# A change to a kernel

A Trainium2 kernel in Tile. Each change is traced through the code before it is run; then its result is given, and at the end why.

## The inputs

The reference program's inputs, by name, type and shape:

~~~text
x: float32 [3125, 256]
src: int32 [53125]
dst: int32 [53125]
edge_attr_8: float32 [53125, 8]
L0_gnn_Wq: float32 [256, 256]
L0_gnn_Wk: float32 [256, 256]
L0_gnn_Wv: float32 [256, 256]
L0_gnn_Wo: float32 [256, 256]
L0_ffn_sW1: float32 [256, 256]
L0_ffn_sb1: float32 [256]
L0_ffn_sW2: float32 [256, 128]
L0_ffn_sb2: float32 [128]
L0_ffn_sW3: float32 [128, 256]
L0_ffn_sb3: float32 [256]
L0_ffn_eW1: float32 [4, 256, 128]
L0_ffn_eb1: float32 [4, 128]
L0_ffn_eW2: float32 [4, 128, 64]
L0_ffn_eb2: float32 [4, 64]
L0_ffn_eW3: float32 [4, 64, 256]
L0_ffn_eb3: float32 [4, 256]
L0_ffn_gW: float32 [256, 4]
L0_ffn_gb: float32 [4]
L1_gnn_W_in: float32 [256, 256]
L1_gnn_b_in: float32 [256]
L1_gnn_W_agg: float32 [3, 256, 256]
L1_gnn_W_self: float32 [3, 256, 256]
L1_gnn_b_hid: float32 [3, 256]
L1_gnn_W_out: float32 [256, 256]
L1_gnn_b_out: float32 [256]
L1_ffn_Wr: float32 [256, 8]
L1_ffn_br: float32 [8]
L1_ffn_ln_g: float32 [8, 256]
L1_ffn_ln_b: float32 [8, 256]
L1_ffn_W1: float32 [8, 256, 1024]
L1_ffn_b1: float32 [8, 1024]
L1_ffn_W2: float32 [8, 1024, 256]
L1_ffn_b2: float32 [8, 256]
L2_gnn_W: float32 [256, 256]
L2_gnn_b: float32 [256]
L2_ffn_Wr: float32 [256, 8]
L2_ffn_br: float32 [8]
L2_ffn_W1: float32 [8, 256, 256]
L2_ffn_b1: float32 [8, 256]
L2_ffn_g1: float32 [8, 256]
L2_ffn_be1: float32 [8, 256]
L2_ffn_m1: float32 [8, 256]
L2_ffn_v1: float32 [8, 256]
L2_ffn_W2: float32 [8, 256, 256]
L2_ffn_b2: float32 [8, 256]
L2_ffn_g2: float32 [8, 256]
L2_ffn_be2: float32 [8, 256]
L2_ffn_m2: float32 [8, 256]
L2_ffn_v2: float32 [8, 256]
L2_ffn_Wo: float32 [8, 256, 256]
L2_ffn_bo: float32 [8, 256]
L3_gnn_W_self: float32 [256, 256]
L3_gnn_W_neigh: float32 [256, 256]
L3_gnn_b: float32 [256]
L3_ffn_W_fx: float32 [256, 512]
L3_ffn_b_fx: float32 [512]
L3_ffn_W_x: float32 [256, 512]
L3_ffn_b_x: float32 [512]
L3_ffn_W_slice: float32 [64, 64]
L3_ffn_b_slice: float32 [64]
L3_ffn_W_q: float32 [64, 64]
L3_ffn_W_k: float32 [64, 64]
L3_ffn_W_v: float32 [64, 64]
L3_ffn_W_out: float32 [512, 256]
L3_ffn_b_out: float32 [256]
L3_ffn_temperature: float32 [1, 8, 1, 1]
~~~

## The kernel

This version passes the check below. Parts that the changes do not touch are left out, as marked.

~~~python
import math
from contextlib import ExitStack, contextmanager
import concourse.bass as bass
import concourse.tile as tile
from concourse import mybir
from concourse.bass import ds
from concourse.masks import make_identity
from concourse._compat import with_exitstack
F32 = mybir.dt.float32
F32R = mybir.dt.float32r
I32 = mybir.dt.int32
BF16 = mybir.dt.bfloat16
AF = mybir.ActivationFunctionType
ALU = mybir.AluOpType
AX = mybir.AxisListType
DVE = mybir.EngineType.DVE
PSUM = bass.MemoryType.PSUM
DRAM = bass.MemoryType.DRAM
N, D = 3125, 256
P, T = 125, 25
SPREAD = P // 16 * 16
E = 53125
J = E // P
CH = -(-E // 128) + T - 1
CB = CH // 4
S = CH * 128
W = 12
# ... lines 28 to 35 left out
GT = P // GN
G = T * GT
WC, PC = 18, 6
# ... lines 39 to 42 left out
BLK = 256
NB = (2 * N + 8 * (BLK - 1)) // BLK
LEAST = -(-2 * N // (2 * BLK)) * 2
EB = -(-N // BLK)
DX = D + 4
R_TOKEN, R_TOP, R_SECOND, R_FIRST = D, D + 1, D + 2, D + 3
ROWS = 1280
@with_exitstack
def gnn_ffn_kernel(ctx: ExitStack, tc: tile.TileContext, a, out: bass.AP):
    nc = tc.nc
    data_dep = mybir.DependencyInfo(mybir.DependencyClass.Sync, mybir.DependencyReason.DATA)
    const = ctx.enter_context(tc.tile_pool(name="const", bufs=1, reuse_waits="tile"))
    wpools, wsizes = [], []
    dram = ctx.enter_context(tc.tile_pool(name="dram", bufs=1, space=DRAM))
    ident = const.tile([128, 128], F32, name="ident")
    make_identity(nc, ident)
    iota = const.tile([128, CH], F32, name="iota")
    nc.gpsimd.iota(iota, pattern=[[1, CH]], base=0, channel_multiplier=0,
                   allow_small_or_imprecise_dtypes=True)
    ones = const.tile([128, 128], F32, name="ones")
    nc.vector.memset(ones, 1.0)
# ... lines 64 to 67 left out
    pcol = const.tile([128, 1], F32, name="pcol")
    nc.gpsimd.iota(pcol, pattern=[[0, 1]], base=0, channel_multiplier=1,
                   allow_small_or_imprecise_dtypes=True)
    later = const.tile([3, 2], F32, name="later")
    for k in range(2):
        nc.vector.tensor_scalar(later[:, k:k + 1], pcol[:3], k + 0.5, -1.0, ALU.is_gt, ALU.mult)
    ident_r = const.tile([P, P + 1], F32R, name="ident_r")
    nc.vector.tensor_copy(ident_r, ident[:P, :P + 1])
    x = const.tile([P, T, D], F32, name="x")
    def move(queue, to, of):
        queue.dma_start(to[:SPREAD], of[:SPREAD])
        return queue.dma_start(to[SPREAD:], of[SPREAD:])
# ... lines 80 to 87 stand in the diff
            with weights_of_pool(p, sizes):
                yield p
    @contextmanager
    def weights_of_pool(p, sizes):
        wpools.append(p)
        wsizes.append(sizes)
        yield
        wpools.pop()
# ... lines 96 to 98 left out
    def rows(*names):
        t = wpools[-1].tile([1, 16], F32, name="wrows", tag="wrows")
        got, at = [], 0
        for name in names:
# ... lines 103 to 105 left out
            got.append(t[:, at:at + n])
            at += n
        return got
    def bias_rows(*names):
# ... lines 110 to 112 left out
        got, at = [], 0
        for name in names:
            n = a[name].shape[-1]
            nc.scalar.dma_start(v[:, at:at + n], a[name].to_broadcast([3, n]))
            got.append(t[:, at:at + n])
            at += n
        for k in range(2):
            nc.vector.tensor_copy(h[:, :at], v[:, :at])
            nc.vector.scalar_tensor_tensor(v[:, :at], h[:, :at], later[:, k:k + 1], v[:, :at],
                                           ALU.mult, ALU.add)
        nc.vector.tensor_copy(t[:, :at], v[:, :at])
        return got
    def spread(name):
        n = a[name].shape[-1]
        t = wpools[-1].tile([P, 8], F32, name="wspread", tag="wspread")
        nc.scalar.dma_start(t[:, :n], a[name].to_broadcast([P, n]))
# ... lines 129 to 147 left out
    turn = [0]
    def evacuate(dst, src):
        turn[0] ^= 1
        if turn[0]:
# ... lines 152 to 154 left out
    def normalize(pool, dst, src, n, tag, scale=None):
        st = pool.tile([P, 4, 6], F32, name="st" + tag)
        mv = pool.tile([P, 4, 2], F32, name="mv" + tag)
        rs = pool.tile([P, 4], F32, name="rs" + tag)
        for i in range(n):
            nc.vector.bn_stats(st[:, i, :], src[:, i, :])
            nc.vector.bn_aggr(mv[:, i, :], st[:, i, :])
# ... lines 162 to 164 left out
        if scale is not None:
            nc.vector.tensor_mul(rs[:, :n], rs[:, :n], scale)
        for i in range(n):
            nc.vector.tensor_scalar(dst[:, i, :], src[:, i, :], mv[:, i, 0:1], rs[:, i:i + 1],
                                    ALU.subtract, ALU.mult)
# ... lines 170 to 176 left out
    def product(ps, terms, bias=None):
        last = len(terms) - 1
        if bias is not None:
            nc.tensor.matmul(ps, ones_h[:, :ps.shape[0]], bias, start=True, stop=False)
        for i, (l, r) in enumerate(terms):
            nc.tensor.matmul(ps, l, r, start=(bias is None and i == 0), stop=(i == last))
    def quotient(q, r, key, qi, off):
        nc.vector.tensor_scalar(qi, key, 1.0 / P, None, ALU.mult)
        nc.vector.tensor_copy(q, qi)
        for op, add in ((ALU.is_lt, ALU.subtract), (ALU.is_ge, ALU.add)):
            nc.vector.scalar_tensor_tensor(r, q, -float(P), key, ALU.mult, ALU.add)
# ... lines 188 to 204 stand in the diff
            o.rearrange("p n (d w) -> p n d w", w=2),
            columns[:, :m].rearrange("p (d w) -> p d w", w=2).unsqueeze(1).to_broadcast([p_, n, m // 2, 2]),
            idx.unsqueeze(2).to_broadcast([p_, n, m // 2, 2]), ALU.is_equal)
    def twice(v):
        return v.unsqueeze(2).to_broadcast([*v.shape, 2])
    def fan(ap):
        return ap.rearrange("p i q -> p (i q)")
# ... lines 212 to 215 left out
    flag = mid.tile([1, 1], I32, name="flag")
    ways = {}
    def chunk_tiles(pool):
        rec_c = pool.tile([128, 11, CH], F32, name="rec_c")
        back_c = pool.tile([128, 2, CH], F32, name="back_c")
        src_c = pool.tile([128, CH], I32, name="src_c")
        dst_c = pool.tile([128, CH], I32, name="dst_c")
        tile_c = pool.tile([1, CH], I32, name="tile_c")
        back_tile_c = pool.tile([1, CH], I32, name="back_tile_c")
# ... lines 225 to 227 left out
    def edge_pass(table, acc, pool, psum, way="forward", weighted=False, counted=False):
# ... lines 229 to 231 left out
        for c0 in range(0, CH, 8):
            _, at = nc.values_load_multi_w_load_instructions(
                tiles[0:1, c0:c0 + 8], engines=[DVE], min_val=0, max_val=T - 1,
                skip_runtime_bounds_check_because="a count of 24 comparisons lies in 0..24")
            for c in range(c0, c0 + 8):
                g = pool.tile([128, D], F32, name="g", bufs=8)
                nc.gpsimd.indirect_dma_start(
                    out=g, out_offset=None, in_=table,
                    in_offset=bass.IndirectOffsetOnAxis(ap=from_c[:, c:c + 1], axis=0))
                oh = pool.tile([128, P], F32, name="oh", bufs=4)
                nc.vector.tensor_scalar(oh, iota[:, :P], row_c[:, c:c + 1], None, ALU.is_equal)
                ps = psum.tile([P, 512], F32, name="agg", bufs=4)
                if weighted:
                    gw = pool.tile([128, D], F32, name="gw", bufs=4)
                    nc.vector.tensor_mul(
                        gw.rearrange("p (h d) -> p h d", h=H), g.rearrange("p (h d) -> p h d", h=H),
                        rec_c[:, 0:H, c].unsqueeze(2).to_broadcast([128, H, HD]))
                    nc.tensor.matmul(ps[:, :D], oh, gw, start=True, stop=True)
                    nc.tensor.matmul(ps[:, D:n], oh, rec_c[:, 0:H + 1, c], start=True, stop=True)
                else:
                    nc.tensor.matmul(ps[:, :D], oh, g, start=True, stop=True)
                    if counted:
                        nc.tensor.matmul(ps[:, D:n], oh, ones[:, 0:1], start=True, stop=True)
                to = acc[:, ds(at[c - c0], 1), :].rearrange("p a d -> p (a d)")
                nc.vector.tensor_add(to, to, ps[:, :n])
    def scatter(name, table, pos, rec, after=None):
        sent = []
        for j in range(J):
            st = nc.gpsimd.indirect_dma_start(
# ... lines 261 to 264 left out
            if after is not None:
                tc.add_manual_dep(st.ins, after.ins.name, data_dep, reason="after the fill")
            sent.append(st)
        return sent
    def loads_after(loads, sent):
        for ld in loads:
            for st in sent:
                tc.add_manual_dep(ld.ins, st.ins.name, data_dep, reason="all rows scattered")
    def rank(pool, psum, dig, nb, pos, before, zeros, tiles=None):
        cnt = pool.tile([P, nb], F32, name=f"cnt{nb}", bufs=1)
        for k in range(nb):
            junk = pool.tile([P, J], F32, name="junk", bufs=1)
            nc.vector.tensor_scalar(junk, dig, float(k), 0.0, ALU.is_equal, ALU.add,
                                    accum_out=cnt[:, k:k + 1])
            yield
        ps = psum.tile([128, 512], F32, name="tr")
        nc.tensor.matmul(ps[:P, 0:nb], before[:P, :P], cnt, start=True, stop=True)
        nc.tensor.matmul(ps[:P, 128:128 + nb], ones[:P, :P], cnt, start=True, stop=True)
        tot = pool.tile([P, nb], F32, name=f"tot{nb}", bufs=1)
        base = pool.tile([P, nb], F32, name=f"base{nb}", bufs=1)
        if tiles is not None:
            ti = pool.tile([P, nb], I32, name="ti", bufs=1)
            nc.vector.tensor_scalar(ti, ps[:P, 128:128 + nb], 127.0, None, ALU.add)
            nc.vector.tensor_scalar(ti, ti, 7, None, ALU.arith_shift_right)
            nc.vector.tensor_copy(tot, ti)
        else:
            nc.vector.tensor_copy(tot, ps[:P, 128:128 + nb])
        nc.vector.tensor_tensor_scan(base, tot, zeros[:, :nb], 0.0, ALU.add, ALU.add)
        nc.vector.tensor_sub(base, base, tot)
        if tiles is not None:
            tid = pool.tile([1, CH], F32, name="tid", bufs=1)
            nc.vector.memset(tid, 0.0)
            for t in range(1, T):
                nc.vector.scalar_tensor_tensor(tid, iota[0:1, :], base[0:1, t:t + 1], tid,
                                               ALU.is_ge, ALU.add)
            nc.vector.tensor_copy(tiles, tid)
            nc.vector.tensor_scalar(base, base, 128.0, None, ALU.mult)
        nc.vector.scalar_tensor_tensor(base, base, -1.0, ps[:P, 0:nb], ALU.add, ALU.add)
        for k in range(nb):
            oh = pool.tile([P, J], F32, name="eq", bufs=2)
            nc.vector.tensor_scalar(oh, dig, float(k), None, ALU.is_equal)
            run = pool.tile([P, J], F32, name="run", bufs=2)
            nc.vector.tensor_tensor_scan(run, oh, zeros[:, :J], base[:, k:k + 1], ALU.add, ALU.add)
            nc.vector.copy_predicated(pos, oh.bitcast(I32), run)
            yield
    def attention_sorted(both):
        rec_c, back_c = ways["rec"], ways["back_rec"]
        _, src_c, tile_c = ways["forward"]
        _, dst_c, back_tile_c = ways["backward"]
        q_d = dram.tile([N, D], F32, name="q_d")
        k_d = dram.tile([N, D], F32, name="k_d")
        v_d = dram.tile([N, D], F32, name="v_d")
        rec_a = dram.tile([E, W], F32, name="rec_a")
        rec_b = dram.tile([S, W], F32, name="rec_b")
        rec_d = dram.tile([S, W], F32, name="rec_d")
        rec_r = dram.tile([S, 2], F32, name="rec_r")
        wp = Packer()
        wqkv = wp.put(kk(a["wqkv"]), 128, (2, 768))
        wo = wp.put(kk(a["wo"]), 128, (2, D))
        with ExitStack() as es:
            sp = es.enter_context(tc.tile_pool(name="sort", bufs=1, reuse_waits="tile"))
            psum = es.enter_context(tc.tile_pool(name="ps_sort", bufs=2, space=PSUM, reuse_waits="tile"))
            before = sp.tile([128, 128], F32, name="before")
# ... lines 328 to 335 stand in the diff
            nc.sync.dma_start(dst_i, a["dst"].rearrange("(p j) -> p j", p=P))
            rec = sp.tile([P, J, W], F32, name="rec")
            key = sp.tile([P, J], F32, name="key")
            row = sp.tile([P, J], F32, name="row")
            til = sp.tile([P, J], F32, name="til")
            qi = sp.tile([P, J], I32, name="qi")
            off = sp.tile([P, J], F32, name="off")
            def split(nodes):
                nc.vector.tensor_copy(key, nodes)
                quotient(til, row, key, qi, off)
# ... lines 346 to 348 left out
            nc.scalar.copy(rec[:, :, F_ROW], row)
            nc.scalar.copy(rec[:, :, F_DST], key)
            with ExitStack() as e2:
# ... lines 352 to 354 left out
                for t0, n in GROUPS:
# ... lines 356 to 360 left out
                    for i in range(n):
# ... lines 362 to 365 left out
                        nc.scalar.activation(qkv[:, 0, i, :], p1[:, 0:D], AF.Copy,
                                             scale=float(HD) ** 0.5)
# ... lines 368 to 371 left out
            with ExitStack() as e2:
# ... lines 373 to 376 left out
                steps = rank(rp, psum, row, P, pos, before, zeros)
                done, total = 0, 2 * P
                JB = 85
                for j in range(J):
# ... lines 381 to 385 left out
                    nc.gpsimd.indirect_dma_start(
                        out=kt, out_offset=None, in_=k_d,
                        in_offset=bass.IndirectOffsetOnAxis(ap=src_i[:, j:j + 1], axis=0))
                    qt = gp.tile([P, D], F32, name="qt")
                    nc.gpsimd.indirect_dma_start(
                        out=qt, out_offset=None, in_=q_d,
                        in_offset=bass.IndirectOffsetOnAxis(ap=dst_i[:, j:j + 1], axis=0))
# ... lines 393 to 405 left out
            sent = scatter("sort_a", rec_a, qi, rec)
            fill = sp.tile([128, CH // 10, W], F32, name="fill")
# ... lines 408 to 412 left out
            with ExitStack() as e2:
                rp = e2.enter_context(tc.tile_pool(name="rank_b", bufs=2, reuse_waits="tile"))
                rec2 = rp.tile([P, J, W], F32, name="rec2", bufs=1)
                ld = nc.sync.dma_start(rec2, rec_a.rearrange("(p j) w -> p j w", p=P))
# ... lines 417 to 425 left out
                sent = scatter("sort_b", rec_b, posb, rec2)
                for st in sent:
                    for f in fills:
                        tc.add_manual_dep(st.ins, f.ins.name, data_dep, reason="after the fill")
# ... lines 430 to 447 left out
        with ExitStack() as es:
            fp = es.enter_context(tc.tile_pool(name="smax", bufs=1, reuse_waits="tile"))
            psum = es.enter_context(tc.tile_pool(name="ps_smax", bufs=2, space=PSUM, reuse_waits="tile"))
            pm = fp.tile([128, CH, W], F32, name="pm")
            ld = nc.sync.dma_start(pm, rec_b.rearrange("(p c) w -> p c w", p=128))
            loads_after([ld], sent)
            leap = fp.tile([128, CH + 1], F32, name="leap")
# ... lines 455 to 519 left out
        with ExitStack() as es:
            fp = es.enter_context(tc.tile_pool(name="turn", bufs=1, reuse_waits="tile"))
# ... lines 522 to 527 left out
            for b in range(4) if both else ():
                ld = nc.sync.dma_start(cr[:, b], rec_r[b * CB * 128:(b + 1) * CB * 128, :].rearrange(
# ... lines 530 to 560 left out
                at = ap.tile([128, 2, 4, P], F32, name="at")
# ... lines 562 to 566 left out
    def gates(pool, psum, lt, n, wg, bias, ne, top):
        ps = psum.tile([P, 512], F32, name="tr")
# ... lines 569 to 595 left out
        for e in range(ne):
            one = g[:, :, e:e + 1]
# ... lines 598 to 610 left out
        ps = psum.tile([128, 512], F32, name="tr")
# ... lines 612 to 630 left out
    class Experts0:
# ... lines 632 to 639 left out
        def step(self, ready):
# ... lines 641 to 714 left out
    def convolutions_by_edge():
# ... lines 716 to 720 left out
        b_in, b0, b1, b2, b_out = bias_rows("b_in", "b_hid0", "b_hid1", "b_hid2", "b_out")
        tables = [dram.tile([N, D], F32, name=f"h{l}_d") for l in range(3)]
        with ExitStack() as es:
# ... lines 724 to 741 left out
            for l, bias in enumerate((b0, b1, b2)):
# ... lines 743 to 754 left out
                    at = pool.tile([128, 2, 4, P], F32, name="at")
# ... lines 756 to 772 left out
    class Router:
        NE = 8
        def __init__(self, big, pool, psum):
            ne = self.NE
            self.pool, self.psum, self.sent, self.at = pool, psum, [], {}
            self.pos = [big.tile([P, T], I32, name=f"pos{s}") for s in range(2)]
            self.token = big.tile([P, T], F32, name="token")
# ... lines 780 to 788 stand in the diff
            self.b2 = pool.tile([ne, D], F32, name="r_b2", bufs=1)
            self.br = pool.tile([P, ne], F32, name="r_br", bufs=1)
            nc.scalar.dma_start(self.wr, kk(a["Wr1"]))
            nc.scalar.dma_start(self.b2, a["ex1_b2"])
            nc.scalar.dma_start(self.br, a["br1"].to_broadcast([P, ne]))
            self.before = pool.tile([P, P], F32, name="r_before", bufs=1)
            nc.vector.tensor_scalar(self.before, iota[:P, :P], pcol[:P], None, ALU.is_gt)
            self.start = pool.tile([P, ne], F32, name="r_start", bufs=1)
            nc.vector.tensor_scalar(self.start, iota[:P, :ne], float(EB * BLK), None, ALU.mult)
        def each(self, name, n):
            return self.pool.tile([P, 4, self.NE], F32, name="r_" + name)[:, :n, :]
        def normed(self, t0, n):
# ... lines 801 to 803 left out
            l2 = pool.tile([P, 4, DX], F32, name="r_l2", bufs=4)
            normalize(pool, l2[:, :, :D], ln, n, "rb")
            self.at[t0] = (ln, l2)
        def gated(self, t0, n):
            pool, psum, ne = self.pool, self.psum, self.NE
            ln, l2 = self.at[t0]
# ... lines 810 to 814 left out
            g, first, cmp_ = self.each("g", n), self.each("rank", n), self.each("cmp", n)
            red = pool.tile([P, 4], F32, name="r_red")[:, :n]
            def over(v, m=ne):
                return v.unsqueeze(2).to_broadcast([P, n, m])
            nc.vector.tensor_tensor(g, ps[:, :n * ne].rearrange("p (i e) -> p i e", e=ne),
                                    self.br.unsqueeze(1).to_broadcast([P, n, ne]), ALU.add)
            nc.vector.tensor_reduce(red, g, AX.X, ALU.max)
            nc.vector.tensor_sub(g, g, over(red))
            nc.scalar.activation(g, g, AF.Exp)
            nc.vector.tensor_reduce(red, g, AX.X, ALU.add)
# ... lines 825 to 827 left out
            for e in range(ne):
                v = g[:, :, e:e + 1]
                if e:
                    nc.vector.tensor_tensor(cmp_[:, :, :e], v.to_broadcast([P, n, e]), g[:, :, :e],
                                            ALU.is_gt)
                nc.vector.tensor_tensor(cmp_[:, :, e:], v.to_broadcast([P, n, ne - e]), g[:, :, e:],
                                        ALU.is_ge)
                nc.vector.tensor_add(first, first, cmp_)
            sel = self.each("sel", n)
            top, second = self.each("top", n), self.each("second", n)
            nc.vector.tensor_scalar(sel, first, 2.5, None, ALU.is_lt)
            nc.vector.tensor_scalar(top, first, 1.5, None, ALU.is_lt)
            nc.vector.tensor_sub(second, sel, top)
            nc.vector.tensor_mul(g, g, sel)
            nc.vector.tensor_reduce(red, g, AX.X, ALU.add)
            nc.vector.reciprocal(red, red)
            nc.vector.tensor_mul(g, g, over(red))
            run = self.each("run", n)
            for i in range(n):
                nc.vector.tensor_copy(run[:, i, :], self.count)
                nc.vector.tensor_add(self.count, self.count, sel[:, i, :])
            self.at[t0] = (l2, g, sel, run, (top, second))
        def placed(self, t0, n):
            pool, psum, ne = self.pool, self.psum, self.NE
            l2, g, sel, run, masks = self.at[t0]
            ps = psum.tile([P, 512], F32, name="tr")
            to = ps[:, :n * ne].rearrange("p (i e) -> p i e", e=ne)
            nc.tensor.matmul(ps[:, :n * ne], self.before, fan(sel), start=True, stop=False)
            nc.tensor.matmul(ps[:, :n * ne], ones[:P, :P], fan(run), start=False, stop=True)
            gt = turned_gates(pool, psum, g, n, ne)
            slot_, cmp_ = self.each("slot", n), self.each("cmp2", n)
            nc.vector.tensor_tensor(slot_, to, self.start.unsqueeze(1).to_broadcast([P, n, ne]), ALU.add)
            slots = pool.tile([P, 4], F32, name="r_slots")[:, :n]
            for s in range(2):
                nc.vector.tensor_mul(cmp_, slot_, masks[s])
                nc.vector.tensor_reduce(slots, cmp_, AX.X, ALU.add)
                nc.vector.tensor_copy(self.pos[s][:, t0:t0 + n], slots)
                nc.vector.tensor_mul(cmp_, g, masks[s])
                nc.vector.tensor_reduce(l2[:, :n, R_TOP + s], cmp_, AX.X, ALU.add)
            nc.vector.tensor_tensor(cmp_, masks[0], iota[:P, :ne].unsqueeze(1).to_broadcast([P, n, ne]),
                                    ALU.mult)
            nc.vector.tensor_reduce(l2[:, :n, R_FIRST], cmp_, AX.X, ALU.add)
            nc.vector.tensor_copy(l2[:, :n, R_TOKEN], self.token[:, t0:t0 + n])
# ... lines 871 to 882 stand in the diff
            gt = self.at[t0]
            for i in range(n):
                po = self.psum.tile([P, D], F32, name="po")
                product(po, [(gt[:, i, :], self.b2)])
                nc.vector.tensor_add(x[:, t0 + i, :], x[:, t0 + i, :], po)
            move(nc.sync, self.rows_of(t0, n), x[:, t0:t0 + n, :])
# ... lines 889 to 901 stand in the diff
            nc.vector.tensor_copy(ec[:, :, 12], iota[:, :ne])
            nc.vector.tensor_copy(ec[:, :, 0:2], cols[:, 0:16].rearrange("p (e c) -> p e c", e=ne))
            nc.vector.tensor_copy(ec[:, :, 2:4], cols[:, 16:32].rearrange("p (e c) -> p e c", e=ne))
            nc.vector.tensor_copy(ec[:, :, 4:12], cols[:, 32:96].rearrange("p (e c) -> p e c", e=ne))
            nc.scalar.dma_start(ec_d.rearrange("e p c -> p e c"), ec)
            with ExitStack() as e2:
                pool = e2.enter_context(tc.tile_pool(name="ex1g", bufs=2, reuse_waits="tile"))
                psum = e2.enter_context(tc.tile_pool(name="ps_ex1g", bufs=2, space=PSUM, reuse_waits="tile"))
                if route is None:
                    route = Router(big, pool, psum)
                    for t0, n in GROUPS:
# ... lines 913 to 964 stand in the diff
                w2 = wp.put(a["ex1_W2"][ds(e, 1)].rearrange("e (k p) n -> p (e k) n", p=128), 128,
                            (8, D))
                c = wp.put(ec_d[ds(e, 1)].rearrange("e p c -> p (e c)"), 128, (13,))
                to = pool.tile([128, R], I32, name="to", bufs=3)
                one, two = (pool.tile([128, R], F32, name=v) for v in ("one", "two"))
                nc.vector.tensor_scalar(one, xs[:, :, R_TOKEN], 0.0, behind, ALU.is_equal, ALU.mult)
                nc.vector.scalar_tensor_tensor(to, xs[:, :, R_TOKEN], -1.0, one, ALU.add, ALU.add)
                gate = pool.tile([128, R], F32, name="gate", bufs=3)
                for w, col, op in ((one, R_TOP, ALU.is_equal), (two, R_SECOND, ALU.not_equal)):
                    nc.vector.scalar_tensor_tensor(w, xs[:, :, R_FIRST], c[:, 12:13], xs[:, :, col],
                                                   op, ALU.mult)
                nc.vector.tensor_add(gate, one, two)
                xe = pool.tile([128, 2, BLK], F32, name="xe")
                for k in range(2):
                    ps = psum.tile([128, 512], F32, name="tr")
                    for r in range(R):
                        nc.tensor.transpose(ps[:, r * 128:(r + 1) * 128],
                                            xs[:, r, k * 128:(k + 1) * 128], ident)
                    nc.vector.tensor_scalar(xe[:, k, :], ps[:, :BLK], c[:, k:k + 1],
                                            c[:, 2 + k:3 + k], ALU.mult, ALU.add)
                hid = pool.tile([128, 8, BLK], F32, name="hid")
                for m in range(8):
                    ps = psum.tile([128, 512], F32, name="hid_ps")
                    product(ps[:, :BLK], [(w1[:, k, m * 128:(m + 1) * 128], xe[:, k, :])
                                          for k in range(2)])
                    nc.scalar.activation(hid[:, m, :], ps[:, :BLK], AF.Gelu, bias=c[:, 4 + m:5 + m])
                ys = pool.tile([128, R, D], F32, name="ys")
                for r in range(R):
                    po = psum.tile([128, D], F32, name="po")
                    product(po, [(hid[:, m, r * 128:(r + 1) * 128], w2[:, m, :]) for m in range(8)])
                    nc.vector.tensor_scalar(ys[:, r, :], po, gate[:, r:r + 1], None, ALU.mult)
                    nc.gpsimd.indirect_dma_start(
                        out=x_d, in_=ys[:, r, :], in_offset=None, compute_op=ALU.add,
                        out_offset=bass.IndirectOffsetOnAxis(ap=to[:, r:r + 1], axis=0))
            for b0 in range(0, LEAST, 8):
                run(b0, min(8, LEAST - b0))
            def more(b):
                if b < NB:
                    with tc.If(total > b):
                        run(b, 2)
                        more(b + 2)
            total = nc.values_load(block_n[0:1, 0:1], min_val=LEAST, max_val=NB,
                                   skip_runtime_bounds_check_because="the lists fill so many blocks")
            more(LEAST)
            ahead()
            for g, (t0, n) in enumerate(GROUPS):
                move((nc.sync, nc.scalar)[g % 2], x[:, t0:t0 + n, :], route.rows_of(t0, n))
    def convolution2_by_edge():
        wp = Packer()
        w = wp.put(kk(a["W2g"]), 128, (2, D))
        table = dram.tile([N, D], F32, name="g_d")
        with ExitStack() as es:
# ... lines 1017 to 1020 left out
            nc.scalar.dma_start(bias, a["b2g"].to_broadcast([P, D]))
# ... lines 1022 to 1073 left out
    def experts2(v=None, gating=None):
        with ExitStack() as es:
            big = es.enter_context(tc.tile_pool(name="ex2", bufs=1, reuse_waits="tile"))
# ... lines 1077 to 1153 left out
                at = pool.tile([128, 2, 4, P], F32, name="at")
# ... lines 1155 to 1159 left out
    def slices(v=None):
        G = 64
# ... lines 1162 to 1169 left out
        with ExitStack() as es:
            big = es.enter_context(tc.tile_pool(name="slc", bufs=1, reuse_waits="tile"))
# ... lines 1172 to 1201 left out
            with ExitStack() as e2:
# ... lines 1203 to 1219 left out
                    ps = psum.tile([128, 512], F32, name="row")
# ... lines 1221 to 1230 left out
                ps = psum.tile([128, 512], F32, name="row")
# ... lines 1232 to 1248 left out
                        ps = psum.tile([P, 512], F32, name="row")
# ... lines 1250 to 1253 left out
                def gather(t, sw, row):
                    ps = psum.tile([128, 512], F32, name="tr")
                    for q in range(4):
                        two = sw[:, 2 * q:2 * q + 2, :].rearrange("p h g -> p (h g)")
# ... lines 1258 to 1260 left out
                behind = []
# ... lines 1262 to 1277 left out
            with ExitStack() as e2:
# ... lines 1279 to 1284 left out
                def each(f):
                    ps = psum.tile([128, 512], F32, name="s")
                    for h in range(H):
                        f(ps[:G, h * G:(h + 1) * G], slice(h * G, (h + 1) * G))
                    return ps
# ... lines 1290 to 1331 left out
    an_d = dram.tile([P, T, T * P], BF16, name="an_d")
    rows_d = dram.tile([3, N], F32, name="rows_d")
    INV_SRC, INV_DST, DIS = range(3)
    def attention(windows, experts):
# ... lines 1336 to 1341 left out
        with ExitStack() as es:
            big = es.enter_context(tc.tile_pool(name="att", bufs=1, reuse_waits="tile"))
# ... lines 1344 to 1355 left out
            def gathered(at):
                kv = rows_tile()
                for c in range(PC):
                    got = nc.gpsimd.indirect_dma_start(
                        out=kv[:, c, KO:], out_offset=None, in_=kv_d,
                        in_offset=bass.IndirectOffsetOnAxis(ap=src_i[:, at + c:at + c + 1], axis=0))
                    if len(under_way) > 2:
                        tc.add_manual_dep(got.ins, under_way[-3].ins.name, data_dep, reason="in turn")
# ... lines 1364 to 1373 left out
            last = (P - 1) * J
# ... lines 1375 to 1387 left out
            def begins():
# ... lines 1389 to 1405 left out
                step = pool.tile([1, WC], F32, name="step", bufs=1)
# ... lines 1407 to 1416 left out
            def fetched(table, b, n, name):
                w = pool.tile([WB, 128 * n], table.dtype, name=name, bufs=5 if n == 1 else 2)
                nc.gpsimd.indirect_dma_start(
                    out=w, out_offset=None, in_=table,
                    in_offset=bass.IndirectOffsetOnAxis(ap=at[:, b:b + 1], axis=0))
# ... lines 1422 to 1426 left out
            def edges_in():
# ... lines 1428 to 1434 left out
                base = pool.tile([128, T, WC], F32, name="base", bufs=1)
                nc.gpsimd.iota(base, pattern=[[P, T], [0, WC]], base=0, channel_multiplier=0,
                               allow_small_or_imprecise_dtypes=True)
# ... lines 1438 to 1549 left out
            def weighted(s):
                s.acc = psum.tile([P, 512], F32, name="acc", bufs=1)
                for p, kv in enumerate(s.kv):
# ... lines 1553 to 1556 left out
                    of = pool.tile([128, PC, P], F32, name="oh_f")
# ... lines 1558 to 1574 left out
                s.at = pool.tile([128, 2, P], F32, name="at")
# ... lines 1576 to 1584 left out
            for t in range(T + 1):
# ... lines 1586 to 1595 left out
                after = one_hot(t + 1) if t + 1 < T else None
# ... lines 1597 to 1632 left out
        ps = psum.tile([128, 512], F32, name="bk")
# ... lines 1634 to 1637 left out
    class Windows:
# ... lines 1639 to 1643 left out
        def next(self):
            next(self.steps, None)
        def all(self, first):
# ... lines 1647 to 1657 left out
            self.row = pool.tile([128, G, 2], BF16, name="row_h", bufs=1)
# ... lines 1659 to 1662 left out
            for t0 in range(0, T, n):
# ... lines 1664 to 1669 left out
                ptr = pool.tile([GT, n], I32, name="ptr", bufs=1)
                nc.vector.tensor_scalar(ptr, ps[:GT, 0:n], float(E - 128), None, ALU.min)
                nc.vector.tensor_scalar(over[:, t0:t0 + n], ps[:GT, 128:128 + n], 128.5, None, ALU.is_gt)
                nc.sync.dma_start(ptr_d.rearrange("(t g) -> g t", g=GT), ptr)
                at = pool.tile([P, 1], I32, name="win_p", bufs=1)
                nc.sync.dma_start(at, ptr_d.rearrange("(q o) -> q o", o=1))
                if t0 + n == T:
                    nc.vector.tensor_reduce(flags[:GT, 1:2], over, AX.X, ALU.add)
                yield
                got = []
                for k in ("src", "dst"):
                    w = pool.tile([P, 128], I32, name="win_" + k, bufs=1)
                    nc.gpsimd.indirect_dma_start(
                        out=w, out_offset=None, in_=a[k].rearrange("(e o) -> e o", o=1),
                        in_offset=bass.IndirectOffsetOnAxis(ap=at, axis=0))
                    got.append(w)
                yield
                ps = self.ps()
                for k, w in enumerate(got):
# ... lines 1689 to 1694 left out
                yield
                til, row, off, base = (small(v) for v in ("til", "row", "off", "base"))
                quotient(til, row, src_f, small("qi", I32), off)
                yield
                nc.vector.tensor_scalar(base, iota[:, :P], float(GN), float(t0 * P), ALU.mult, ALU.add)
                nc.vector.tensor_sub(dst_f, dst_f, base)
                nc.vector.tensor_scalar(off, dst_f, 0.0, None, ALU.is_ge)
                nc.vector.tensor_scalar(base, dst_f, float(GN), None, ALU.is_lt)
                nc.vector.tensor_mul(off, off, base)
                to = slice(t0 * GT, (t0 + n) * GT)
                nc.vector.tensor_copy(self.row[:, to], twice(row))
                nc.vector.scalar_tensor_tensor(base, til, 1.0, off, ALU.add, ALU.mult)
                nc.vector.tensor_scalar(self.tile[:, to], twice(base), -1.0, None, ALU.add)
                nc.vector.scalar_tensor_tensor(dst_f, til, float(GN), dst_f, ALU.mult, ALU.add)
                nc.vector.scalar_tensor_tensor(base, dst_f, 1.0, off, ALU.add, ALU.mult)
                nc.vector.tensor_scalar(self.column[:, to], twice(base), -1.0, None, ALU.add)
                yield
    def blocks(pool, psum, windows):
        iota_h = pool.tile([128, HC], BF16, name="iota_h", bufs=1)
        nc.vector.tensor_copy(iota_h, iota[:, :HC])
        windows.ps = lambda: psum.tile([128, 512], F32, name="bk")
        to_row(psum, pool, INV_DST, deg_inv)
        dis = pool.tile([P, T], F32, name="dis_b", bufs=1)
        nc.vector.tensor_scalar(dis, deg, 1.0, None, ALU.add)
        nc.scalar.activation(dis, dis, AF.Sqrt)
        nc.vector.reciprocal(dis, dis)
# ... lines 1721 to 1728 stand in the diff
            return o
        for t in range(T):
            windows.next()
            hr, hc, hs = hot("hr", row_h, t, HC), hot("hc", col_h, t, HC), hot("hs", til_h, t, T + 1)
            ab = pool.tile([P, T, GT, GN], BF16, name="ab")
            for g0 in range(0, GT, 4):
                n = min(4, GT - g0)
# ... lines 1736 to 1743 left out
            move(nc.sync, at_d[:, t, :], ab.rearrange("p s g d -> p (s g d)"))
            an = pool.tile([P, T * P], BF16, name="an")
            for s0 in range(0, T, 8):
                n = min(8, T - s0)
                ps = psum.tile([128, 1024], BF16, name="bk")
                for s in range(s0, s0 + n):
                    nc.tensor.transpose(ps[:P, (s - s0) * 128:(s - s0) * 128 + P],
# ... lines 1751 to 1759 stand in the diff
        nc.vector.reciprocal(inv, inv)
        to_row(psum, pool, INV_SRC, inv)
        fl = pool.tile([P, 1], F32, name="fl", bufs=1)
        nc.vector.tensor_reduce(fl, flags, AX.X, ALU.add)
        ps = psum.tile([128, 512], F32, name="bk")
        nc.tensor.matmul(ps[:1, 0:1], ones[:P, 0:1], fl, start=True, stop=True)
        fl1 = pool.tile([1, 1], F32, name="fl1", bufs=1)
        nc.vector.tensor_scalar(fl1, ps[:1, 0:1], 0.5, None, ALU.is_gt)
        nc.vector.tensor_copy(flag, fl1)
    def split_parts(pool, hp, v, n, bufs=None):
# ... lines 1770 to 1777 left out
    def fetch(pool, table, forward, g, m0):
        t0, n = GROUPS[g]
        c = n * P
        if forward:
            b = pool.tile([P, 4, MB, P], BF16, name="blk", bufs=3)
            move(nc.sync, b[:, :n], table[:, t0:t0 + n, m0 * P:(m0 + MB) * P].rearrange(
# ... lines 1784 to 1786 left out
        move(nc.sync, b[:, :, :c], table[:, m0:m0 + MB, t0 * P:t0 * P + c])
        return b[:, :, :c].rearrange("p m (i q) -> p i m q", i=n)
    def block_pass(pool, psum, hp, v, table, forward, ready, post, own=False, early=()):
        early = list(early)
        steps = [(g, m) for g in range(len(GROUPS)) for m in range(T)]
        part, cast = [None], {}
        def bring(i):
            g, m = steps[i]
            t0, n = GROUPS[g]
            if m % MB == 0:
                part[0] = early.pop(0) if early else fetch(pool, table, forward, g, m)
# ... lines 1798 to 1801 left out
            to = nc.scalar.copy if i % 2 else nc.vector.tensor_copy
            to(f[:, :n, :], part[0][:, :n, m % MB, :])
            if own and t0 <= m < t0 + n:
# ... lines 1805 to 1809 left out
        for i, (g, m) in enumerate(steps):
# ... lines 1811 to 1833 left out
        at = pool.tile([128, 2, 4 * P], F32, name="at", bufs=1)
# ... lines 1835 to 1837 left out
    def convolutions(big, bpool):
# ... lines 1839 to 1843 left out
        b_in, b0, b1, b2, b_out = bias_rows("b_in", "b_hid0", "b_hid1", "b_hid2", "b_out")
        with ExitStack() as es:
# ... lines 1846 to 1848 left out
            cpool = es.enter_context(tc.tile_pool(name="conv", bufs=2, reuse_waits="tile"))
            other = ExitStack()
            v = other.enter_context(tc.tile_pool(name="conv_v", bufs=1, reuse_waits="tile")).tile([P, T, D], F32, name="v")
            with ExitStack() as e2:
                pool = e2.enter_context(tc.tile_pool(name="conv_in", bufs=2, reuse_waits="tile"))
                for g, (t0, n) in enumerate(GROUPS):
                    own = (pool, cpool)[g % 2]
# ... lines 1856 to 1863 left out
            pool, route, behind, late = cpool, [], [], []
# ... lines 1865 to 1867 left out
            for l, bias in enumerate((b0, b1, b2)):
                def post(t0, n, agg, l=l, bias=bias):
                    if l == 2 and not route:
                        other.close()
                        rpool = es.enter_context(tc.tile_pool(name="route", bufs=2, reuse_waits="tile"))
# ... lines 1873 to 1908 left out
            route = route[0]
# ... lines 1910 to 1915 left out
    def convolution2(v, gpool, bpool, early):
        wp = Packer()
        w = wp.put(kk(a["W2g"]), 128, (2, D))
        gating, behind = Gating(gpool, v, wp), []
# ... lines 1920 to 1980 left out
    with weights("main"):
# ... lines 1982 to 1990 left out
        with ExitStack() as later_pools, ExitStack() as count_pools:
# ... lines 1992 to 1999 left out
            with tc.tile_pool(name="gates", bufs=2, reuse_waits="tile") as gpool:
# ... lines 2001 to 2004 left out
    raised = nc.values_load(flag[0:1, 0:1], min_val=0, max_val=1,
                            skip_runtime_bounds_check_because="a comparison gives 0 or 1")
# ... lines 2007 to 2014 left out
def layouts(i):
# ... lines 2016 to 2019 left out
    def row(v):
# ... lines 2021 to 2060 left out
~~~

## The check

Each version is built for the chip and then run in the instruction-level simulator with its race detector on. The run must end, and the outputs must be finite and agree with the reference within bounds. A version can fail by a data race, a semaphore race, a deadlock, NaN or inf, wrong values, a read of memory that it has not written, or a refusal by the build. The simulator fills memory that was never written with NaN and refuses most reads of bytes that still belong to an earlier tile. Tile gives a tile its slot at its first write; tiles of one tag take their slots in the order in which the code first writes them, while other ready work may be reordered; a deadlock over slots is found when the kernel is built.

## Change 1, to the kernel above

~~~diff
--- before.py
+++ after.py
@@ -80,8 +80,8 @@
     def load_x(groups, queue):
         for t0, n in groups:
             move(queue, x[:, t0:t0 + n, :], a["x"].rearrange("(t p) d -> p t d", p=P)[:, t0:t0 + n, :])
-    xs_d = dram.tile([(8 * EB + 1) * BLK, DX], F32, name="xs_d")
-    xs_fill = []
+    NOWHERE = 8 * EB * BLK
+    xs_d = dram.tile([NOWHERE + 128, DX], I32, name="xs_d")
     @contextmanager
     def weights(name, bufs=2, sizes=(SLOT, ROWS), side="left"):
         with tc.tile_pool(name="w" + name, bufs=bufs, side=side, reuse_waits="tile") as p:
@@ -188,17 +188,6 @@
             nc.vector.tensor_scalar(off, r, 0.0 if op == ALU.is_lt else float(P), None, op)
             nc.vector.tensor_tensor(q, q, off, add)
         nc.vector.scalar_tensor_tensor(r, q, -float(P), key, ALU.mult, ALU.add)
-    def clear_slots(pool, behind=lambda: None):
-        nothing = pool.tile([128, 3 * DX], F32, name="nothing", bufs=1)
-        nc.vector.memset(nothing, 0.0)
-        slots = xs_d.rearrange("(p a r) d -> a p (r d)", p=128, a=10).rearrange("a p (h w) -> a p h w", w=3 * DX)
-        xs_fill.clear()
-        for part in range(10):
-            st, other = nc.sync.dma_start(slots[part], nothing.unsqueeze(1).to_broadcast([128, 7, 3 * DX])), behind()
-            if other is not None:
-                tc.add_manual_dep(st.ins, other.ins.name, data_dep, reason="in turn")
-            xs_fill.append(st)
-            yield
     def one_hots(o, idx, columns):
         p_, n, m = o.shape
         nc.vector.tensor_tensor(
@@ -328,8 +317,6 @@
             nc.vector.tensor_scalar(before, iota[:, :128], pcol, None, ALU.is_gt)
             zeros = sp.tile([P, J], F32, name="zeros")
             nc.vector.memset(zeros, 0.0)
-            for _ in clear_slots(sp):
-                pass
             src_i = sp.tile([P, J], I32, name="src_i")
             dst_i = sp.tile([P, J], I32, name="dst_i")
             nc.sync.dma_start(src_i, a["src"].rearrange("(p j) -> p j", p=P))
@@ -780,9 +767,10 @@
             nc.gpsimd.iota(self.token, pattern=[[1, T]], base=1, channel_multiplier=T,
                            allow_small_or_imprecise_dtypes=True)
             self.x_d = dram.tile([N + 128, D], F32, name="x_d")
-            spare = big.tile([128, D], F32, name="spare")
+            spare = big.tile([128, DX], F32, name="spare")
             nc.vector.memset(spare, 0.0)
-            nc.scalar.dma_start(self.x_d[N:, :], spare)
+            nc.scalar.dma_start(self.x_d[N:, :], spare[:, :D])
+            nc.scalar.dma_start(xs_d[NOWHERE:, :], spare.bitcast(I32))
             self.count = big.tile([P, ne], F32, name="count")
             nc.vector.memset(self.count, 0.0)
             self.wr = pool.tile([128, 2, ne], F32, name="r_wr", bufs=1)
@@ -871,12 +859,10 @@
             for i in range(n):
                 for s in range(2):
                     st = nc.gpsimd.indirect_dma_start(
-                        out=xs_d, in_=l2[:, i, :], in_offset=None,
+                        out=xs_d, in_=l2[:, i, :].bitcast(I32), in_offset=None,
                         out_offset=bass.IndirectOffsetOnAxis(ap=self.pos[s][:, t0 + i:t0 + i + 1], axis=0))
                     tc.declare_no_dep(st.ins, group="tokens", reason="each row of its own")
                     tc.add_to_no_dep_group("tokens", st.ins)
-                    for f in xs_fill:
-                        tc.add_manual_dep(st.ins, f.ins.name, data_dep, reason="after the fill")
                     self.sent.append(st)
             self.at[t0] = gt
         def shifted(self, t0, n):
@@ -889,13 +875,13 @@
         def rows_of(self, t0, n):
             return self.x_d[:N, :].rearrange("(p t) d -> p t d", p=P)[:, t0:t0 + n, :]
     def experts1(route=None, ahead=lambda: None):
-        ne = 8
+        ne, R = 8, BLK // 128
         ec_d = dram.tile([ne, 128, 13], F32, name="ec_d")
         with ExitStack() as es:
             big = es.enter_context(tc.tile_pool(name="ex1", bufs=1, reuse_waits="tile"))
             block_e = big.tile([1, NB], I32, name="block_e")
-            block_i = big.tile([1, NB], I32, name="block_i")
             block_n = big.tile([1, 1], I32, name="block_n")
+            places = big.tile([128, NB, R], I32, name="places")
             cols = big.tile([128, 96], F32, name="cols")
             nc.scalar.dma_start(cols, a["cols1"])
             ec = big.tile([128, ne, 13], F32, name="ec")
@@ -913,52 +899,64 @@
                         for f in (route.normed, route.gated, route.placed, route.shifted):
                             f(t0, n)
                 ps = psum.tile([128, 512], F32, name="tr")
-                nc.tensor.matmul(ps[:P, 0:ne], ones[:P, :P], route.count, start=True, stop=True)
-                ti = pool.tile([P, ne], I32, name="ti", bufs=1)
-                nb = pool.tile([P, ne], F32, name="nb", bufs=1)
-                base = pool.tile([P, ne], F32, name="base", bufs=1)
-                nil = pool.tile([P, ne], F32, name="nil", bufs=1)
+                nc.tensor.matmul(ps[:, 0:ne], ones[:P, :], route.count, start=True, stop=True)
+                def each(name, dtype=F32):
+                    return pool.tile([128, ne], dtype, name=name, bufs=1)
+                ti, nb, base, nil = each("ti", I32), each("nb"), each("base"), each("nil")
                 nc.vector.memset(nil, 0.0)
-                nc.vector.tensor_scalar(ti, ps[:P, 0:ne], float(BLK - 1), None, ALU.add)
+                nc.vector.tensor_scalar(ti, ps[:, 0:ne], float(BLK - 1), None, ALU.add)
                 nc.vector.tensor_scalar(ti, ti, BLK.bit_length() - 1, None, ALU.arith_shift_right)
                 nc.vector.tensor_copy(nb, ti)
                 nc.vector.tensor_tensor_scan(base, nb, nil, 0.0, ALU.add, ALU.add)
-                leap = pool.tile([P, ne], F32, name="leap_e", bufs=1)
+                ge = pool.tile([128, ne - 1, NB], F32, name="ge", bufs=1)
+                step = pool.tile([128, ne - 1, NB], F32, name="step_e", bufs=1)
+                nc.vector.tensor_tensor(ge, iota[:, :NB].unsqueeze(1).to_broadcast([128, ne - 1, NB]),
+                                        base[:, :ne - 1].unsqueeze(2).to_broadcast([128, ne - 1, NB]), ALU.is_ge)
+                def over_blocks(name, by=None):
+                    to, of = pool.tile([128, NB], F32, name=name, bufs=1), ge
+                    if by is not None:
+                        nc.vector.tensor_tensor(step, ge, by.unsqueeze(2).to_broadcast([128, ne - 1, NB]), ALU.mult)
+                        of = step
+                    nc.vector.tensor_reduce(to, of.rearrange("p e b -> p b e"), AX.X, ALU.add)
+                    return to
+                nc.vector.tensor_copy(block_e, over_blocks("expert_b")[0:1, :])
+                nc.vector.tensor_scalar(block_n, base[0:1, ne - 1:ne], float(LEAST), None, ALU.max)
+                leap, end = each("leap_e"), each("end_e")
                 nc.vector.tensor_scalar(leap, nb, -1.0, float(EB), ALU.mult, ALU.add)
-                be = pool.tile([1, NB], F32, name="be", bufs=1)
-                bi = pool.tile([1, NB], F32, name="bi", bufs=1)
-                ge = pool.tile([1, NB], F32, name="ge", bufs=1)
-                nc.vector.memset(be, 0.0)
-                nc.vector.tensor_copy(bi, iota[0:1, :NB])
-                for e in range(1, ne):
-                    nc.vector.tensor_scalar(ge, iota[0:1, :NB], base[0:1, e - 1:e], None, ALU.is_ge)
-                    nc.vector.tensor_add(be, be, ge)
-                    nc.vector.scalar_tensor_tensor(bi, ge, leap[0:1, e - 1:e], bi, ALU.mult, ALU.add)
-                nc.vector.tensor_scalar(bi, bi, float(8 * EB), None, ALU.min)
-                nc.vector.tensor_copy(block_e, be)
-                nc.vector.tensor_scalar(block_n, base[0:1, ne - 1:ne], float(LEAST), None, ALU.max)
-                nc.vector.tensor_copy(block_i, bi)
+                nc.vector.tensor_sub(end, base, nb)
+                nc.vector.scalar_tensor_tensor(end, end, float(BLK), ps[:, 0:ne], ALU.mult, ALU.add)
+                at = over_blocks("place_b", leap[:, :ne - 1])
+                nc.vector.tensor_add(at, at, iota[:, :NB])
+                nc.vector.tensor_sub(leap[:, :ne - 1], end[:, 1:], end[:, :ne - 1])
+                left = over_blocks("left_b", leap[:, :ne - 1])
+                nc.vector.tensor_scalar(left, left, end[:, 0:1], None, ALU.add)
+                nc.vector.scalar_tensor_tensor(left, iota[:, :NB], -float(BLK), left, ALU.mult, ALU.add)
+                spare_row = pool.tile([128, 1], F32, name="spare_row", bufs=1)
+                nc.vector.tensor_scalar(spare_row, pcol, float(NOWHERE), None, ALU.add)
+                place = pool.tile([128, NB, R], F32, name="place", bufs=1)
+                used = pool.tile([128, NB, R], F32, name="used", bufs=1)
+                for r in range(R):
+                    nc.vector.tensor_scalar(used[:, :, r], left, float(-128 * r), pcol, ALU.add, ALU.is_gt)
+                    nc.vector.tensor_scalar(place[:, :, r], at, float(BLK), float(128 * r - NOWHERE),
+                                            ALU.mult, ALU.add)
+                nc.vector.tensor_mul(place, place, used)
+                nc.vector.tensor_scalar(places, place, spare_row, None, ALU.add)
             sent, x_d = route.sent, route.x_d
             behind = big.tile([128, 1], F32, name="behind")
             nc.vector.tensor_scalar(behind, pcol, N + 1.0, None, ALU.add)
             pool = es.enter_context(tc.tile_pool(name="ex1w", bufs=2, reuse_waits="tile"))
             psum = es.enter_context(tc.tile_pool(name="ps_ex1", bufs=2, space=PSUM, reuse_waits="tile"))
-            R = BLK // 128
             def run(b0, n):
                 _, at = nc.values_load_multi_w_load_instructions(
                     block_e[0:1, b0:b0 + n], engines=[mybir.EngineType.SP], min_val=0, max_val=ne - 1,
                     skip_runtime_bounds_check_because="a count of 7 comparisons lies in 0..7")
-                _, places = nc.values_load_multi_w_load_instructions(
-                    block_i[0:1, b0:b0 + n], engines=[mybir.EngineType.SP],
-                    min_val=0, max_val=8 * EB,
-                    skip_runtime_bounds_check_because="a minimum with the last block's place")
-                for e, place in zip(at, places):
-                    block(e, place)
-            def block(e, place):
+                for b, e in enumerate(at):
+                    block(b0 + b, e)
+            def block(b, e):
                 xs = pool.tile([128, R, DX], F32, name="xs", bufs=3)
-                ld = nc.sync.dma_start(xs, xs_d.rearrange("(b r p) d -> b p r d", p=128, r=R)[
-                    ds(place, 1)].rearrange("b p r d -> p (b r) d"))
-                loads_after([ld], sent)
+                loads_after([nc.gpsimd.indirect_dma_start(
+                    out=xs[:, r, :].bitcast(I32), out_offset=None, in_=xs_d,
+                    in_offset=bass.IndirectOffsetOnAxis(ap=places[:, b, r:r + 1], axis=0)) for r in range(R)], sent)
                 wp = Packer()
                 w1 = wp.put(a["ex1_W1"][ds(e, 1)].rearrange("e (k p) n -> p (e k) n", p=128), 128,
                             (2, 1024))
@@ -1721,8 +1719,6 @@
         to_row(psum, pool, DIS, dis)
         row_h, til_h, col_h = windows.row, windows.tile, windows.column
         ps_n = psum.tile([P, T], F32, name="bdeg", bufs=1)
-        stored = []
-        clear = clear_slots(pool, lambda: stored[-3])
         def hot(name, v, t, n):
             o = pool.tile([128, GT, n], BF16, name=name)
             one_hots(o, v[:, t * GT:(t + 1) * GT, :], iota_h)
@@ -1751,9 +1747,7 @@
                                         ab[:, s].rearrange("p g d -> p (g d)"), ident_h[:P, :P])
                 evacuate(an[:, s0 * P:(s0 + n) * P].rearrange("p (s r) -> p s r", s=n),
                          ps.rearrange("p (s r) -> p s r", s=8)[:P, :n, :P])
-            stored.append(move(nc.sync, an_d[:, t, :], an))
-            if t > 2 and t % 2 == 0:
-                next(clear, None)
+            move(nc.sync, an_d[:, t, :], an)
             yield
         inv = pool.tile([P, T], F32, name="inv_src", bufs=1)
         nc.vector.tensor_scalar(inv, ps_n, 1.0, None, ALU.max)
~~~

### Trace

1. Hunks in order.
- `xs_d` becomes `[NOWHERE + 128, DX]` I32 and `xs_fill` goes.
- `clear_slots` goes, with its call in `attention_sorted` and the `clear`/`stored` pair in `blocks`.
- `Router` widens `spare` to `[128, DX]` and adds a scalar-queue DMA into `xs_d[NOWHERE:, :]`.
- The scatter bitcasts `l2` and loses its manual edges to the fills.
- `experts1` drops `block_i`, adds `places` [128, NB, R], and computes the block tables on 128 partitions with new tags `step_e`, `end_e`, `expert_b`, `place_b`, `left_b`, `spare_row`, `place`, `used`.
- `run` loads only the expert register. `block(b, e)` gathers `xs` with two indirect DMAs on gpsimd.

2. Constants. `EB` = ceil(3125/256) = 13, so `NOWHERE` = 8·13·256 = 26624 and `xs_d` has 26752 rows. `NB` = 8290//256 = 32 and `LEAST` = 26. `R` = 2. `more` runs b = 26, 28, 30, so the last block is 31, and `places[:, 31, 1:2]` lies inside the tile. `run(24, 2)` is the last unconditional trip.

3. The matmul `ps[:, 0:ne], ones[:P, :], route.count` has K = 125, M = 128, N = 8. `ones` is [128, 128], so the stationary slice [125, 128] is written. All 128 output rows hold the expert totals; `start=True` overwrites. The later read `ps[:, 0:ne]` in `scalar_tensor_tensor` is the only PSUM tensor input of that instruction, the other being `end` in SBUF. This keeps to the one-PSUM-input rule that the Trainium skill gives for VectorE under "PSUM — Partial Sum Buffer".

4. `ge` is [128, 7, 32]: `iota[:, :NB]` broadcast over e, against `base[:, :7]` broadcast over b. The reduce reads "p e b -> p b e" along X and gives [128, 32]. The partition stays dim 0, so the access is legal. `expert_b` at b counts bases at or below b, which is 0..7, as before. `block_e` copies row 0 and casts to I32.

5. Place by hand, with counts 300, 0, 700, and the rest 5250 over five experts. nb = 2, 0, 3, ..., base = 2, 2, 5, .... `leap` = 13 − nb = 11, 13, 10, ....
- b = 0: the sum is 0, `at` = 0.
- b = 2: bases 2 and 2 give 24, so `at` = 26 = 2·13, the first block of expert 2.
- b = 4: `at` = 28, the third block of expert 2.
The scatter's start is `EB * BLK` per expert, so expert 2 starts at row 6656 = 26·256. The two agree.

6. Does overwriting `leap[:, :ne - 1]` spoil the place sum? `over_blocks("place_b", ...)` is written earlier and read `leap` through `step`; Tile orders the write after that read, and the second use of `step` after the first reduce. `end` is read only there, at two shifts.

7. Left. `end` = (base − nb)·256 + count: 300, 512, 512+700 = 1212. At b = 0 `left` = 300. At b = 1 it is 44. At b = 2 both ge are 1: 300 + 212 + 700 − 512 = 700. At b = 4 it is 188. Past the total, `left` = end_7 − 256·b is at most 0, since count_7 ≤ 256·nb_7. An empty last expert gives the same sign.

8. `used` for r is (left − 128r) > p. At b = 4: r = 0 gives all rows, r = 1 gives p < 60, together 188. `place` = at·256 + 128r − 26624, times `used`, plus p + 26624. Used rows become at·256 + 128r + p, unused ones 26624 + p, at most 26751. Every index is in bounds, and all values are integers far below 2^24, so the fp32 arithmetic and the I32 cast are exact. For blocks past the total, any value of `at` is multiplied by 0 while finite.

9. Is each used row written by the scatter? `self.before` holds m > k, so its product counts earlier partitions; `run` summed over partitions adds all earlier columns. Slots of one expert are thus 0..count−1 with no hole, and `count` sums the same `sel`. Each token has two selected experts and sends twice. The four extra columns R_TOKEN, R_TOP, R_SECOND and R_FIRST of `l2` are all written before the send. Unwritten NaN rows are therefore never indexed.

10. Spare rows: `memset(spare, 0.0)`, then the DMA with a bitcast; bits of 0.0 are integer 0, and source and destination are both 4-byte I32, so no cast arises on the scalar queue, where casts are not allowed. `self.x_d[N:, :]` receives `spare[:, :D]`, 256 columns, as before. In `block`, token 0 gives `one` = p + 3126, `to` = p + 3125, the spare rows of `x_d`; both gate columns are 0, so the gate is 0 and the added value is finite.

11. Who orders the spare write against a gather? The fills once had explicit edges, and those are gone. The new write goes to the tile `xs_d` on the scalar queue; the scatter names `out=xs_d` whole and the gather names `in_=xs_d` whole. Tile's history tracks RAW and WAW on the tile. `declare_no_dep` names the group "tokens", whose printed members are the scatters only; the spare DMA is not added to it. So the gather either meets the spare write directly, or meets a scatter that itself overlaps it. How the builder keeps the history behind a grouped write is not printed, which leaves some doubt. Scatter rows and spare rows are disjoint, so no data race exists between those two.

12. Gather against scatters: both are SWDGE, and the Trainium skill says under "DMA: Bandwidth & Descriptors" that one queue does not order a read after a write. `loads_after([... for r in range(R)], sent)` gives each of the two gathers a Sync edge on every scatter. That closes it, inside the `tc.If` bodies as well.

13. Operands. `used` takes an immediate and the pointer `pcol`, fp32 [128, 1]. `places` takes `spare_row`, written just before. All SBUF inputs start at partition 0. `xs[:, r, :].bitcast(I32)` is [128, 260] and matches a row of `xs_d`. `places` lives in `big`, so it outlives the closed `e2` pool; `place`, `used` and `spare_row` are last read inside it.

14. Slots and waits. `xs` keeps 3 buffers; block b+3's gathers wait for block b's readers, which need weights on other queues and nothing later on gpsimd. Block b's accumulating sends come after its own gathers in code order, so no cycle shows. Growth is about 2.3 KiB in `ex1g` and 272 bytes in `big`; `ex1w` opens after `ex1g` closes. `nothing` (3120 bytes) leaves `blocks`. The surrounding pools are left out, so no total can be formed.

15. Removed names: `xs_fill`, `clear_slots`, `block_i` and `stored` have no remaining use in printed lines. `next(clear, None)` is gone with its generator, and no semaphore wait stands on it.

16. Weighing. Index arithmetic, bounds, initialisation and operand rules close. The riskiest new access is the gather of rows 26624 + p, ordered after `nc.scalar.dma_start(xs_d[NOWHERE:, :], ...)` only by Tile's tracking of `xs_d`; that write to the same tile, outside the "tokens" group, is the line that closes it. If that failed, a data race would come first. The forecast is a pass.

Verdict before the run: it passes the check (chance of passing: 82 in 100).

### Result

The version passed the check. It also gave the right result on a Trainium2 chip.

## Why change 1 passed

A near version produced NaN or inf:

~~~text
NonfiniteError: xs_d_81 has 8060 nan elements, 12.109375%
~~~

From that version to this one (the hunks that bear on the fault; one other is left out):

~~~diff
--- before.py
+++ after.py
@@ -81,5 +81,6 @@
         for t0, n in groups:
             move(queue, x[:, t0:t0 + n, :], a["x"].rearrange("(t p) d -> p t d", p=P)[:, t0:t0 + n, :])
-    xs_d = dram.tile([(8 * EB + 1) * BLK, DX], F32, name="xs_d")
+    NOWHERE = 8 * EB * BLK
+    xs_d = dram.tile([NOWHERE + 128, DX], I32, name="xs_d")
     @contextmanager
     def weights(name, bufs=2, sizes=(SLOT, ROWS), side="left"):
@@ -767,7 +768,8 @@
                            allow_small_or_imprecise_dtypes=True)
             self.x_d = dram.tile([N + 128, D], F32, name="x_d")
-            spare = big.tile([128, D], F32, name="spare")
+            spare = big.tile([128, DX], F32, name="spare")
             nc.vector.memset(spare, 0.0)
-            nc.scalar.dma_start(self.x_d[N:, :], spare)
+            nc.scalar.dma_start(self.x_d[N:, :], spare[:, :D])
+            nc.scalar.dma_start(xs_d[NOWHERE:, :], spare.bitcast(I32))
             self.count = big.tile([P, ne], F32, name="count")
             nc.vector.memset(self.count, 0.0)
@@ -858,5 +860,5 @@
                 for s in range(2):
                     st = nc.gpsimd.indirect_dma_start(
-                        out=xs_d, in_=l2[:, i, :], in_offset=None,
+                        out=xs_d, in_=l2[:, i, :].bitcast(I32), in_offset=None,
                         out_offset=bass.IndirectOffsetOnAxis(ap=self.pos[s][:, t0 + i:t0 + i + 1], axis=0))
                     tc.declare_no_dep(st.ins, group="tokens", reason="each row of its own")
@@ -874,15 +876,11 @@
             return self.x_d[:N, :].rearrange("(p t) d -> p t d", p=P)[:, t0:t0 + n, :]
     def experts1(route=None, ahead=lambda: None):
-        ne = 8
+        ne, R = 8, BLK // 128
         ec_d = dram.tile([ne, 128, 13], F32, name="ec_d")
         with ExitStack() as es:
             big = es.enter_context(tc.tile_pool(name="ex1", bufs=1, reuse_waits="tile"))
             block_e = big.tile([1, NB], I32, name="block_e")
-            block_i = big.tile([1, NB], I32, name="block_i")
             block_n = big.tile([1, 1], I32, name="block_n")
-            left = big.tile([128, NB], F32, name="left")
-            slot_of = big.tile([128, BLK // 128], F32, name="slot_of")
-            nc.gpsimd.iota(slot_of, pattern=[[128, BLK // 128]], base=0, channel_multiplier=1,
-                           allow_small_or_imprecise_dtypes=True)
+            places = big.tile([128, NB, R], I32, name="places")
             cols = big.tile([128, 96], F32, name="cols")
             nc.scalar.dma_start(cols, a["cols1"])
@@ -913,48 +911,51 @@
                 ge = pool.tile([128, ne - 1, NB], F32, name="ge", bufs=1)
                 step = pool.tile([128, ne - 1, NB], F32, name="step_e", bufs=1)
-                total = pool.tile([128, NB], F32, name="total_e", bufs=1)
-                leap, end = each("leap_e"), each("end_e")
                 nc.vector.tensor_tensor(ge, iota[:, :NB].unsqueeze(1).to_broadcast([128, ne - 1, NB]),
                                         base[:, :ne - 1].unsqueeze(2).to_broadcast([128, ne - 1, NB]), ALU.is_ge)
-                def over_blocks(by=None):
-                    of = ge
+                def over_blocks(name, by=None):
+                    to, of = pool.tile([128, NB], F32, name=name, bufs=1), ge
                     if by is not None:
                         nc.vector.tensor_tensor(step, ge, by.unsqueeze(2).to_broadcast([128, ne - 1, NB]), ALU.mult)
                         of = step
-                    nc.vector.tensor_reduce(total, of.rearrange("p e b -> p b e"), AX.X, ALU.add)
-                    return total
-                nc.vector.tensor_copy(block_e, over_blocks()[0:1, :])
+                    nc.vector.tensor_reduce(to, of.rearrange("p e b -> p b e"), AX.X, ALU.add)
+                    return to
+                nc.vector.tensor_copy(block_e, over_blocks("expert_b")[0:1, :])
+                nc.vector.tensor_scalar(block_n, base[0:1, ne - 1:ne], float(LEAST), None, ALU.max)
+                leap, end = each("leap_e"), each("end_e")
                 nc.vector.tensor_scalar(leap, nb, -1.0, float(EB), ALU.mult, ALU.add)
-                at = over_blocks(leap[:, :ne - 1])
-                nc.vector.tensor_add(at, at, iota[:, :NB])
-                nc.vector.tensor_scalar(block_i, at[0:1, :], float(8 * EB), None, ALU.min)
-                nc.vector.tensor_scalar(block_n, base[0:1, ne - 1:ne], float(LEAST), None, ALU.max)
                 nc.vector.tensor_sub(end, base, nb)
                 nc.vector.scalar_tensor_tensor(end, end, float(BLK), ps[:, 0:ne], ALU.mult, ALU.add)
+                at = over_blocks("place_b", leap[:, :ne - 1])
+                nc.vector.tensor_add(at, at, iota[:, :NB])
                 nc.vector.tensor_sub(leap[:, :ne - 1], end[:, 1:], end[:, :ne - 1])
-                nc.vector.scalar_tensor_tensor(left, iota[:, :NB], -float(BLK), over_blocks(leap[:, :ne - 1]),
-                                               ALU.mult, ALU.add)
+                left = over_blocks("left_b", leap[:, :ne - 1])
                 nc.vector.tensor_scalar(left, left, end[:, 0:1], None, ALU.add)
+                nc.vector.scalar_tensor_tensor(left, iota[:, :NB], -float(BLK), left, ALU.mult, ALU.add)
+                spare_row = pool.tile([128, 1], F32, name="spare_row", bufs=1)
+                nc.vector.tensor_scalar(spare_row, pcol, float(NOWHERE), None, ALU.add)
+                place = pool.tile([128, NB, R], F32, name="place", bufs=1)
+                used = pool.tile([128, NB, R], F32, name="used", bufs=1)
+                for r in range(R):
+                    nc.vector.tensor_scalar(used[:, :, r], left, float(-128 * r), pcol, ALU.add, ALU.is_gt)
+                    nc.vector.tensor_scalar(place[:, :, r], at, float(BLK), float(128 * r - NOWHERE),
+                                            ALU.mult, ALU.add)
+                nc.vector.tensor_mul(place, place, used)
+                nc.vector.tensor_scalar(places, place, spare_row, None, ALU.add)
             sent, x_d = route.sent, route.x_d
             behind = big.tile([128, 1], F32, name="behind")
-            nc.vector.tensor_scalar(behind, pcol, float(N), None, ALU.add)
+            nc.vector.tensor_scalar(behind, pcol, N + 1.0, None, ALU.add)
             pool = es.enter_context(tc.tile_pool(name="ex1w", bufs=2, reuse_waits="tile"))
             psum = es.enter_context(tc.tile_pool(name="ps_ex1", bufs=2, space=PSUM, reuse_waits="tile"))
-            R = BLK // 128
             def run(b0, n):
                 _, at = nc.values_load_multi_w_load_instructions(
                     block_e[0:1, b0:b0 + n], engines=[mybir.EngineType.SP], min_val=0, max_val=ne - 1,
                     skip_runtime_bounds_check_because="a count of 7 comparisons lies in 0..7")
-                _, places = nc.values_load_multi_w_load_instructions(
-                    block_i[0:1, b0:b0 + n], engines=[mybir.EngineType.SP],
-                    min_val=0, max_val=8 * EB,
-                    skip_runtime_bounds_check_because="a minimum with the last block's place")
-                for b, (e, place) in enumerate(zip(at, places)):
-                    block(b0 + b, e, place)
-            def block(b, e, place):
+                for b, e in enumerate(at):
+                    block(b0 + b, e)
+            def block(b, e):
                 xs = pool.tile([128, R, DX], F32, name="xs", bufs=3)
-                ld = nc.sync.dma_start(xs, xs_d.rearrange("(b r p) d -> b p r d", p=128, r=R)[
-                    ds(place, 1)].rearrange("b p r d -> p (b r) d"))
-                loads_after([ld], sent)
+                loads_after([nc.gpsimd.indirect_dma_start(
+                    out=xs[:, r, :].bitcast(I32), out_offset=None, in_=xs_d,
+                    in_offset=bass.IndirectOffsetOnAxis(ap=places[:, b, r:r + 1], axis=0)) for r in range(R)], sent)
                 wp = Packer()
                 w1 = wp.put(a["ex1_W1"][ds(e, 1)].rearrange("e (k p) n -> p (e k) n", p=128), 128,
~~~

The fill of `xs_d` is gone, so every row below `8 * EB * BLK` that no token is sent to stays unwritten. The change was most likely to break where a block reads its unused rows.

The message's share gives the size of the refused read. 8060 / 0.12109375 = 66560 = 256 · 260, one block of `xs_d`, and 8060 = 31 · 260. So it was likely one block with 225 rows filled and 31 never written. The near version still read whole blocks with `ds(place, 1)` from an F32 `xs_d`. Its tiles `left` and `slot_of` suggest that it masked the unused rows only afterwards, in a hunk that is not printed; the message is about `xs_d` itself, so the read was refused.

Here `tensor_mul(place, place, used)` followed by adding `spare_row` sends each unused slot p to row `NOWHERE + p`. `nc.scalar.dma_start(xs_d[NOWHERE:, :], spare.bitcast(I32))` writes those rows. `left` and the scatter's dense ranks agree, so every used index names a sent row. `loads_after` orders both gathers after all the scatters.

`xs_d` is now I32 and is passed whole as `in_=xs_d`. An F32 table with these gathers was not run. The deciding rule, that unwritten memory is NaN and must as a rule not be read, comes from the check and the message.

The trace in hindsight. The forecast was right. Steps 8 and 9 decided it: unused slots go to 26624 + p, and used rows have no hole.

Step 6 is false in "`end` is read only there, at two shifts": `end[:, 0:1]` is read again when `left` is finished. Nothing overwrites it in between, so the outcome stands.

Step 14 is false in "272 bytes in `big`": `places` adds 256, `spare` 16, and `block_i` frees 128, so the net is 144 before padding.

Step 14's slot argument rested partly on the left-out `Packer`, and step 11 on unseen tracking of the "tokens" group. The pass settles both doubts for the simulator.

Step 10 treated I32 as a question of casts; the trace did not ask how a check would treat a whole F32 `in_=xs_d`.

To carry over. When a change drops the clearing of a table filled by scatter, check that every row a later load reads was sent or written as a spare row. Masking after the load does not help, and neither the count of filled rows nor the block's place may be off.
